# Finer x3 spill and reload by block, unrolled prologue loads and stores on the sync queue, and a reweighted interleave of APPNP tiles with node batches

A Trainium2 kernel in raw Bass, reviewed for correctness before it was run.

## The reference

~~~python
import numpy as np
import jax
import jax.numpy as jnp
def _softmax(x, axis=-1):
    return jax.nn.softmax(x, axis=axis)
def _gelu(x):
    return jax.nn.gelu(x, approximate=True)
def _silu(x):
    return jax.nn.silu(x)
def _sigmoid(x):
    return jax.nn.sigmoid(x)
def _layernorm(x, axis=-1, eps=1e-05):
    m = jnp.mean(x, axis=axis, keepdims=True)
    v = jnp.var(x, axis=axis, keepdims=True)
    return (x - m) / jnp.sqrt(v + eps)
def _scatter_add(tgt, idx, src, axis=0):
    return tgt.at[idx].add(src)
def _segment_sum(src, seg, n):
    return jax.ops.segment_sum(src, seg, n)
kernel_name = 'mk_gnn_preln_d4_gnn_r64_c60fce'
def setup_inputs(seed: int=0):
    np.random.seed(seed)
    _w = jnp.asarray
    def _rec_inputs():
        import jax
        import jax.numpy as jnp
        _gk = jax.random.key(seed)
        x = -0.0001006 + 1 * jax.random.normal(jax.random.fold_in(_gk, 1), (50000, 96), jnp.float32)
        src = jax.random.randint(jax.random.fold_in(_gk, 2), (12500,), 0, 50000, jnp.int32)
        dst = jnp.minimum((50000 * jax.random.uniform(jax.random.fold_in(_gk, 3), (12500,)) ** 2.0).astype(jnp.int32), 49999)
        _o = jnp.argsort(dst, stable=True)
        src = src[_o]
        dst = dst[_o]
        edge_attr_32 = 0.000196303 + 1.00016 * jax.random.normal(jax.random.fold_in(_gk, 12), (12500, 32), jnp.float32)
        edge_weight = jax.random.uniform(jax.random.fold_in(_gk, 14), (12500,), jnp.float32, 0.0, 0.999998)
        return (x, src, dst, edge_attr_32, edge_weight)
    x, src, dst, edge_attr_32, edge_weight = _rec_inputs()
    def _L0_gnn_setup():
        import jax, jax.numpy as jnp
        import numpy as np
        N = 50000
        E = 12500
        D = 96
        def gcn_conv(x, row, col, ew, W, b):
            n = x.shape[0]
            h = x @ W
            deg = jax.ops.segment_sum(ew, col, num_segments=n) + 1.0
            dinv = jnp.where(deg > 0, jax.lax.rsqrt(deg), 0.0)
            norm = dinv[row] * ew * dinv[col]
            agg = jax.ops.segment_sum(h[row] * norm[:, None], col, num_segments=n)
            agg = agg + h * (dinv * dinv)[:, None]
            return agg + b
        key = jax.random.key(seed)
        ks = jax.random.split(key, 8)
        x = jax.random.normal(ks[0], (N, D), dtype=jnp.float32)
        edge_index = jax.random.randint(ks[1], (2, E), 0, N, dtype=jnp.int32)
        edge_weight = jax.random.uniform(ks[2], (E,), dtype=jnp.float32)
        batch = jnp.zeros((N,), dtype=jnp.int32)
        s = 1.0 / np.sqrt(D)
        W1 = jax.random.normal(ks[3], (D, D), dtype=jnp.float32) * s
        b1 = jnp.zeros((D,), dtype=jnp.float32)
        W2 = jax.random.normal(ks[4], (D, D), dtype=jnp.float32) * s
        b2 = jnp.zeros((D,), dtype=jnp.float32)
        return {'x': x, 'edge_index': edge_index, 'edge_weight': edge_weight, 'batch': batch, 'W1': W1, 'b1': b1, 'W2': W2, 'b2': b2}
    _L0_gnn_all = _L0_gnn_setup()
    _L0_gnn_in = {k: v for k, v in _L0_gnn_all.items() if k in ('W1', 'b1', 'W2', 'b2')}
    del _L0_gnn_all
    def _L1_gnn_setup():
        import jax, jax.numpy as jnp
        import numpy as np
        N_NODES = 50000
        N_EDGES = 12500
        D_IN = 96
        D_HID = 96
        def _sage_conv(x, src, dst, Wl, b, Wr, n_nodes):
            msg = x[src]
            agg = jax.ops.segment_sum(msg, dst, num_segments=n_nodes)
            cnt = jax.ops.segment_sum(jnp.ones((src.shape[0],), x.dtype), dst, num_segments=n_nodes)
            agg = agg / jnp.maximum(cnt, 1.0)[:, None]
            return agg @ Wl.T + b + x @ Wr.T
        key = jax.random.key(seed)
        ks = jax.random.split(key, 8)
        x = jax.random.normal(ks[0], (N_NODES, D_IN), dtype=jnp.float32)
        edge_index = jax.random.randint(ks[1], (2, N_EDGES), 0, N_NODES, dtype=jnp.int64)
        s1 = 1.0 / np.sqrt(D_IN)
        s2 = 1.0 / np.sqrt(D_HID)
        W1l = jax.random.uniform(ks[2], (D_HID, D_IN), jnp.float32, -s1, s1)
        b1 = jax.random.uniform(ks[3], (D_HID,), jnp.float32, -s1, s1)
        W1r = jax.random.uniform(ks[4], (D_HID, D_IN), jnp.float32, -s1, s1)
        W2l = jax.random.uniform(ks[5], (D_HID, D_HID), jnp.float32, -s2, s2)
        b2 = jax.random.uniform(ks[6], (D_HID,), jnp.float32, -s2, s2)
        W2r = jax.random.uniform(ks[7], (D_HID, D_HID), jnp.float32, -s2, s2)
        return {'x': x, 'edge_index': edge_index, 'W1l': W1l, 'b1': b1, 'W1r': W1r, 'W2l': W2l, 'b2': b2, 'W2r': W2r}
    _L1_gnn_all = _L1_gnn_setup()
    _L1_gnn_in = {k: v for k, v in _L1_gnn_all.items() if k in ('W1l', 'b1', 'W1r', 'W2l', 'b2', 'W2r')}
    del _L1_gnn_all
    def _L2_gnn_setup():
        import jax, jax.numpy as jnp
        import numpy as np
        N, E = (50000, 12500)
        ND, ED = (96, 32)
        def _gelu(x):
            return jax.nn.gelu(x, approximate=False)
        key = jax.random.key(seed)
        ks = jax.random.split(key, 16)
        s = lambda fan_in: 1.0 / np.sqrt(fan_in)
        inp = {'x': jax.random.normal(ks[0], (N, ND), jnp.float32), 'edge_index': jax.random.randint(ks[1], (2, E), 0, N, jnp.int32), 'edge_attr': jax.random.normal(ks[2], (E, ED), jnp.float32), 'mW1': jax.random.uniform(ks[3], (ND + ED, ND), jnp.float32, -s(ND + ED), s(ND + ED)), 'mb1': jnp.zeros((ND,), jnp.float32), 'mW2': jax.random.uniform(ks[4], (ND, ND), jnp.float32, -s(ND), s(ND)), 'mb2': jnp.zeros((ND,), jnp.float32), 'gW1': jax.random.uniform(ks[5], (ND + ED, ND), jnp.float32, -s(ND + ED), s(ND + ED)), 'gb1': jnp.zeros((ND,), jnp.float32), 'gW2': jax.random.uniform(ks[6], (ND, 1), jnp.float32, -s(ND), s(ND)), 'gb2': jnp.zeros((1,), jnp.float32), 'uW1': jax.random.uniform(ks[7], (2 * ND, ND), jnp.float32, -s(2 * ND), s(2 * ND)), 'ub1': jnp.zeros((ND,), jnp.float32), 'uW2': jax.random.uniform(ks[8], (ND, ND), jnp.float32, -s(ND), s(ND)), 'ub2': jnp.zeros((ND,), jnp.float32), 'ln_g': jnp.ones((ND,), jnp.float32), 'ln_b': jnp.zeros((ND,), jnp.float32)}
        return inp
    _L2_gnn_all = _L2_gnn_setup()
    _L2_gnn_in = {k: v for k, v in _L2_gnn_all.items() if k in ('mW1', 'mb1', 'mW2', 'mb2', 'gW1', 'gb1', 'gW2', 'gb2', 'uW1', 'ub1', 'uW2', 'ub2', 'ln_g', 'ln_b')}
    del _L2_gnn_all
    def _L3_gnn_setup():
        import jax, jax.numpy as jnp
        import numpy as np
        K = 16
        ALPHA = 0.1
        key = jax.random.key(seed)
        k1, k2 = jax.random.split(key)
        N, E, D = (50000, 12500, 96)
        x = jax.random.normal(k1, (N, D), dtype=jnp.float32)
        edge_index = jax.random.randint(k2, (2, E), 0, N, dtype=jnp.int64)
        return {'x': x, 'edge_index': edge_index}
    _L3_gnn_all = _L3_gnn_setup()
    _L3_gnn_in = {k: v for k, v in _L3_gnn_all.items() if k in ()}
    del _L3_gnn_all
    return {'x': x, 'src': src, 'dst': dst, 'edge_attr_32': edge_attr_32, 'edge_weight': edge_weight, 'L0_gnn_W1': _L0_gnn_in['W1'], 'L0_gnn_b1': _L0_gnn_in['b1'], 'L0_gnn_W2': _L0_gnn_in['W2'], 'L0_gnn_b2': _L0_gnn_in['b2'], 'L1_gnn_W1l': _L1_gnn_in['W1l'], 'L1_gnn_b1': _L1_gnn_in['b1'], 'L1_gnn_W1r': _L1_gnn_in['W1r'], 'L1_gnn_W2l': _L1_gnn_in['W2l'], 'L1_gnn_b2': _L1_gnn_in['b2'], 'L1_gnn_W2r': _L1_gnn_in['W2r'], 'L2_gnn_mW1': _L2_gnn_in['mW1'], 'L2_gnn_mb1': _L2_gnn_in['mb1'], 'L2_gnn_mW2': _L2_gnn_in['mW2'], 'L2_gnn_mb2': _L2_gnn_in['mb2'], 'L2_gnn_gW1': _L2_gnn_in['gW1'], 'L2_gnn_gb1': _L2_gnn_in['gb1'], 'L2_gnn_gW2': _L2_gnn_in['gW2'], 'L2_gnn_gb2': _L2_gnn_in['gb2'], 'L2_gnn_uW1': _L2_gnn_in['uW1'], 'L2_gnn_ub1': _L2_gnn_in['ub1'], 'L2_gnn_uW2': _L2_gnn_in['uW2'], 'L2_gnn_ub2': _L2_gnn_in['ub2'], 'L2_gnn_ln_g': _L2_gnn_in['ln_g'], 'L2_gnn_ln_b': _L2_gnn_in['ln_b']}
def reference(x, src, dst, edge_attr_32, edge_weight, L0_gnn_W1, L0_gnn_b1, L0_gnn_W2, L0_gnn_b2, L1_gnn_W1l, L1_gnn_b1, L1_gnn_W1r, L1_gnn_W2l, L1_gnn_b2, L1_gnn_W2r, L2_gnn_mW1, L2_gnn_mb1, L2_gnn_mW2, L2_gnn_mb2, L2_gnn_gW1, L2_gnn_gb1, L2_gnn_gW2, L2_gnn_gb2, L2_gnn_uW1, L2_gnn_ub1, L2_gnn_uW2, L2_gnn_ub2, L2_gnn_ln_g, L2_gnn_ln_b):
    import jax
    import jax.numpy as jnp
    def _L0_gnn_ref(x, edge_index, edge_weight, batch, W1, b1, W2, b2):
        import jax, jax.numpy as jnp
        import numpy as np
        N = 50000
        E = 12500
        D = 96
        def gcn_conv(x, row, col, ew, W, b):
            n = x.shape[0]
            h = x @ W
            deg = jax.ops.segment_sum(ew, col, num_segments=n) + 1.0
            dinv = jnp.where(deg > 0, jax.lax.rsqrt(deg), 0.0)
            norm = dinv[row] * ew * dinv[col]
            agg = jax.ops.segment_sum(h[row] * norm[:, None], col, num_segments=n)
            agg = agg + h * (dinv * dinv)[:, None]
            return agg + b
        row, col = (edge_index[0], edge_index[1])
        h = jax.nn.relu(gcn_conv(x, row, col, edge_weight, W1, b1))
        h = jax.nn.relu(gcn_conv(h, row, col, edge_weight, W2, b2))
        return h
    def _L1_gnn_ref(x, edge_index, W1l, b1, W1r, W2l, b2, W2r):
        import jax, jax.numpy as jnp
        import numpy as np
        N_NODES = 50000
        N_EDGES = 12500
        D_IN = 96
        D_HID = 96
        def _sage_conv(x, src, dst, Wl, b, Wr, n_nodes):
            msg = x[src]
            agg = jax.ops.segment_sum(msg, dst, num_segments=n_nodes)
            cnt = jax.ops.segment_sum(jnp.ones((src.shape[0],), x.dtype), dst, num_segments=n_nodes)
            agg = agg / jnp.maximum(cnt, 1.0)[:, None]
            return agg @ Wl.T + b + x @ Wr.T
        src, dst = (edge_index[0], edge_index[1])
        n = x.shape[0]
        h = _sage_conv(x, src, dst, W1l, b1, W1r, n)
        h = jax.nn.elu(h)
        h = _sage_conv(h, src, dst, W2l, b2, W2r, n)
        return h
    def _L2_gnn_ref(x, edge_index, edge_attr, mW1, mb1, mW2, mb2, gW1, gb1, gW2, gb2, uW1, ub1, uW2, ub2, ln_g, ln_b):
        import jax, jax.numpy as jnp
        import numpy as np
        N, E = (50000, 12500)
        ND, ED = (96, 32)
        def _gelu(x):
            return jax.nn.gelu(x, approximate=False)
        src, dst = (edge_index[0], edge_index[1])
        edge_input = jnp.concatenate([x[src], edge_attr], axis=-1)
        messages = _gelu(edge_input @ mW1 + mb1) @ mW2 + mb2
        gates = jax.nn.sigmoid(_gelu(edge_input @ gW1 + gb1) @ gW2 + gb2)
        aggregated = jax.ops.segment_sum(messages * gates, dst, num_segments=x.shape[0])
        combined = jnp.concatenate([x, aggregated], axis=-1)
        update = _gelu(combined @ uW1 + ub1) @ uW2 + ub2
        h = x + update
        mu = jnp.mean(h, axis=-1, keepdims=True)
        var = jnp.mean(jnp.square(h - mu), axis=-1, keepdims=True)
        return (h - mu) * jax.lax.rsqrt(var + 1e-05) * ln_g + ln_b
    def _L3_gnn_ref(x, edge_index):
        import jax, jax.numpy as jnp
        import numpy as np
        K = 16
        ALPHA = 0.1
        N = x.shape[0]
        loop = jnp.arange(N, dtype=edge_index.dtype)
        row = jnp.concatenate([edge_index[0], loop])
        col = jnp.concatenate([edge_index[1], loop])
        deg = jax.ops.segment_sum(jnp.ones_like(col, dtype=x.dtype), col, num_segments=N)
        deg_inv_sqrt = jnp.where(deg > 0, jax.lax.rsqrt(jnp.maximum(deg, 1e-30)), 0.0)
        norm = (deg_inv_sqrt[row] * deg_inv_sqrt[col])[:, None]
        h = x
        for _ in range(K):
            h_neighbors = jax.ops.segment_sum(norm * h[row], col, num_segments=N)
            h = (1.0 - ALPHA) * h_neighbors + ALPHA * x
        return h
    edge_index = jnp.stack([src, dst])
    batch0 = jnp.zeros((50000,), jnp.int32)
    h = jnp.maximum(_layernorm(x, axis=-1), 0.0)
    x = x + _L0_gnn_ref(h, edge_index, edge_weight, batch0, L0_gnn_W1, L0_gnn_b1, L0_gnn_W2, L0_gnn_b2)
    h = jnp.maximum(_layernorm(x, axis=-1), 0.0)
    x = x + _L1_gnn_ref(h, edge_index, L1_gnn_W1l, L1_gnn_b1, L1_gnn_W1r, L1_gnn_W2l, L1_gnn_b2, L1_gnn_W2r)
    h = jnp.maximum(_layernorm(x, axis=-1), 0.0)
    x = x + _L2_gnn_ref(h, edge_index, edge_attr_32, L2_gnn_mW1, L2_gnn_mb1, L2_gnn_mW2, L2_gnn_mb2, L2_gnn_gW1, L2_gnn_gb1, L2_gnn_gW2, L2_gnn_gb2, L2_gnn_uW1, L2_gnn_ub1, L2_gnn_uW2, L2_gnn_ub2, L2_gnn_ln_g, L2_gnn_ln_b)
    h = jnp.maximum(_layernorm(x, axis=-1), 0.0)
    x = x + _L3_gnn_ref(h, edge_index)
    return x
_drawn_inputs = setup_inputs
def setup_inputs(seed=0):
    import zlib
    import numpy as np
    out = dict(_drawn_inputs(seed))
    spreads = {'L0_gnn_b1': (0.0, 0.1),
     'L0_gnn_b2': (0.0, 0.1),
     'L2_gnn_mb1': (0.0, 2.0),
     'L2_gnn_mb2': (0.0, 2.0),
     'L2_gnn_gb1': (0.0, 2.0),
     'L2_gnn_ub1': (0.0, 0.314),
     'L2_gnn_ub2': (0.0, 0.1),
     'L2_gnn_ln_g': (1.0, 0.2),
     'L2_gnn_ln_b': (0.0, 0.1)}
    factors = {'edge_attr_32': 8.0,
     'L2_gnn_mW1': 8.0,
     'L2_gnn_mW2': 8.0,
     'L2_gnn_gW1': 8.0,
     'L2_gnn_gW2': 8.0}
    for name, (base, spread) in spreads.items():
        noise = np.random.default_rng([zlib.crc32(name.encode()), seed]).standard_normal(out[name].shape)
        drawn = base * np.exp(spread * noise) if base else spread * noise
        out[name] = jnp.asarray(drawn.astype(out[name].dtype))
    for name, factor in factors.items():
        out[name] = (out[name] * factor).astype(out[name].dtype)
    return out
~~~

## The kernel before

This version passed the check below.

Parts that the change does not touch are left out, as marked.

~~~python
import concourse.bass as bass
from concourse import mybir
from contextlib import ExitStack
F32 = mybir.dt.float32
I32 = mybir.dt.int32
ALU = mybir.AluOpType
ACT = mybir.ActivationFunctionType
P = 125
F = 96
FE = 32
NN = 50000
NE = 12500
T = NE // P
KT = 20
CH = 4
NC = KT // CH
EB = T // KT
NB = NN // P // KT
SLOTS = 20
STEPS = 16
ALPHA = 0.1
EPS = 1e-5
FAR = float(1 << 20)
WN = ["W1", "W2", "WR1", "WL1", "WR2", "WL2", "MW1", "MW2", "GW1", "UA", "UB", "UW2"]
WC = {n: i * F for i, n in enumerate(WN)}
GW2 = len(WN) * F
BC = {n: GW2 + 1 + i for i, n in enumerate(["b1", "s1", "mb", "gb", "ub"])}
WCOLS = GW2 + 6
ED = ["src", "dst", "nxt", "prv"]
def gnn_kernel(nc, x, edges, ew, dst_rows, attr, wts, lnp, ident_in, place, out):
    ctx = ExitStack()
    with ctx:
        def sb(name, shape, dt=F32):
            return ctx.enter_context(nc.sbuf_tensor(name, shape, dt))
        def sem(name):
            return ctx.enter_context(nc.semaphore(name))
        def dram(name, shape):
            return nc.dram_tensor(name, shape, F32).ap()
        V, A, PE = nc.vector, nc.scalar, nc.tensor
        EQ = sb("EQ", [P, T, P])
        XD = sb("XD", [P, T, F])
        HD = sb("HD", [P, T, F])
        M = sb("M", [P, SLOTS, F + FE])
        LX = [sb(f"LX{i}", [P, KT, F]) for i in range(2)]
        LH = [sb(f"LH{i}", [P, KT, F]) for i in range(2)]
        R = M[:].rearrange("p s f -> p (s f)")[:, 0:KT * F].rearrange("p (k f) -> p k f", k=KT)
        HT = sb("HT", [F + 1, 3, CH * P])
        UT = sb("UT", [F + 1, 3, CH * P])
        TE = sb("TE", [128, 2, CH * P])
        TR = sb("TR", [F, 2, CH * P])
        W = sb("W", [128, WCOLS])
        LNG = sb("LNG", [P, 2 * F])
# ... lines 53 to 75 left out
        SB = 25
        def spread(b):
            return HD[:].rearrange("p t f -> p (t f)")[:, b % 3 * SB * P:(b % 3 + 1) * SB * P]
        PT = [ctx.enter_context(nc.psum_tensor(f"PT{i}", [128, 512], F32)) for i in range(2)]
        PA = [ctx.enter_context(nc.psum_tensor(f"PA{i}", [128, 512], F32)) for i in range(2)]
        PB = [ctx.enter_context(nc.psum_tensor(f"PB{i}", [128, 512], F32)) for i in range(2)]
        PS = [ctx.enter_context(nc.psum_tensor(f"PS{i}", [128, 512], F32)) for i in range(2)]
# ... lines 83 to 85 left out
        tabS = [t[NE:2 * NE, :].rearrange("(p t) f -> p t f", t=T) for t in tab]
        x3 = dram("x3", [NE, F]).rearrange("(p t) f -> p t f", t=T)
        xb = x.rearrange("(b p k) f -> b p k f", p=P, k=KT)
        ob = out.rearrange("(b p k) f -> b p k f", p=P, k=KT)
        s_const = sem("s_const")
        s_bc = [sem(f"s_bc{b}") for b in range(T // SB)]
# ... lines 92 to 100 left out
        s_xd = sem("s_xd")
        s_xl = [sem(f"s_xl{i}") for i in range(2)]
        s_hl = [sem(f"s_hl{i}") for i in range(2)]
        s_bn = sem("s_bn")
        s_ln = sem("s_ln")
        s_xb = sem("s_xb")
        s_norm = sem("s_norm")
        s_tp = sem("s_tp")
        s_tev = sem("s_tev")
        s_a = sem("s_a")
        s_aev = sem("s_aev")
        s_eh = sem("s_eh")
        s_elu = sem("s_elu")
        s_b = sem("s_b")
        s_bev = sem("s_bev")
        s_fin = sem("s_fin")
        s_row = sem("s_row")
        s_rst = sem("s_rst")
        s_m0 = [sem(f"s_m0{i}") for i in range(NC)]
        s_attr = [sem(f"s_attr{i}") for i in range(NC)]
        s_g = [sem(f"s_g{i}") for i in range(SLOTS)]
        s_turn = sem("s_turn")
        s_sc = sem("s_sc")
        s_msg = sem("s_msg")
        s_seg = sem("s_seg")
        s_agg = sem("s_agg")
        s_hd = sem("s_hd")
        s_gate = sem("s_gate")
        s_gu = sem("s_gu")
        s_tb = sem("s_tb")
        s_x3r = sem("s_x3r")
        s_x3 = sem("s_x3")
        s_res = sem("s_res")
        s_out = sem("s_out")
        block = ctx.enter_context(nc.Block())
        def lane_rows(view, b):
            return view[bass.ds(b, 1)].rearrange("o p k f -> (o p) k f")
        def w(name, k=F):
            return W[0:k, WC[name]:WC[name] + F]
        def bias(name):
            return W[0:F, BC[name]:BC[name] + 1]
        PRE = NB // 2 - STEPS // 2
        S_CHUNKS = EB * 3 * NC
        N_CHUNKS = PRE * 2 * 3 * NC
        S_ROWS = EB * 2 * NC
        S_NORM = EB * 5 * NC
        S_STAT, N_STAT = EB * 5, PRE * 2 * 5
        NORM_D = S_NORM + PRE * 10 * NC
        NORM_N = NORM_D + 5 * EB
        LN_OPS = 18
        class Count:
            def __init__(self):
                self.t = self.a = self.b = self.e = self.stat = self.norm = 0
                self.v = self.fin = self.row = self.xg0 = 0
        class Fixed:
            def __init__(self, reg, first, pair=0):
                self.reg, self.first, self.pair = reg, first, pair
            def __call__(self, per, base):
                return base if self.reg is None else self.reg * per + base
        A_D = S_CHUNKS + N_CHUNKS
        B_D = S_CHUNKS + S_ROWS + N_CHUNKS
        LAGS = {"g1": 0, "g2": 0, "s1": 0, "s2": 0, "l2": 3}
        STAGES = list(LAGS)
        DC = T // CH
        def plan():
# ... lines 166 to 168 left out
            for g in STAGES:
                lag = LAGS[g]
                last = 2 if g in ("g2", "s2") else 3
                for s in range(DC + lag + last + 1):
# ... lines 173 to 199 left out
                    if g == "l2" and msg < DC:
                        no[g, "tm", msg] = t
                        t += 1
            return no, used_t, used_a, t, a, b
        no, used_t, used_a, T_N, A_N, B_N = plan()
        def slots(g):
            lag, last = LAGS[g], 2 if g in ("g2", "s2") else 3
            ok = lambda c: c if 0 <= c < DC else None
            for s in range(DC + lag + last + 1):
                m = g == "l2"
                yield (ok(s - lag), ok(s - lag - 1), ok(s - lag - 2) if last == 3 else None, ok(s - lag - last),
                       ok(s) if m else None, ok(s - 1) if m else None, ok(s - 2) if m else None)
        NO_SLOT = (None,) * 7
        GATE = CH * F
        def slots_after(g):
            before = NO_SLOT
            for now in slots(g):
                yield now, before
                before = now
            yield NO_SLOT, before
        def b_end(kind, nl, b0, step, lane, i):
            hid = 2 if kind == "S" else 1
            n = [0, hid * nl, 2 * hid * nl][step] * NC
            return b0 + n + (lane * NC + i + 1) * (hid if step < 2 else 1)
        def ut_free(kind, nl, b0, step, lane, i):
            if i >= 3:
                return b_end(kind, nl, b0, step, lane, i - 3)
            q = step * nl + lane - 1
            return b0 - 2 + i if q < 0 else b_end(kind, nl, b0, q // nl, q % nl, i + 2)
        PAIRS = [[0, 1], [2, 3], [4]]
        def seg(rnd, t):
            return rnd * T + t
        N_SLOTS = 6 * (NC + 2)
        HALF, PAUSE = 28, 3
        LEAD, END, TAIL = 6, 38, 22
        def tiles_by(k):
            k = min(k, N_SLOTS - 1)
            if k < HALF + PAUSE:
                return min(T, LEAD + (T - LEAD) * (k + 1) // HALF)
            return T + (T - END - TAIL) * (k + 1 - HALF - PAUSE) // (N_SLOTS - HALF - PAUSE)
        @block.sync
        def _(sp):
            sp.dma_start(W[:], wts).then_inc(s_const, 16)
            sp.dma_start(ident[:], ident_in).then_inc(s_const, 16)
            sp.dma_start(plc[:], place).then_inc(s_const, 16)
            sp.dma_start(ei[:], edges.rearrange("j p t -> p j t")).then_inc(s_const, 16)
            sp.dma_start(dg[:], ew).then_inc(s_const, 16)
            sp.dma_start(LNG[:], lnp.partition_broadcast(P)).then_inc(s_const, 16)
            for b in range(T // SB):
                if b >= 3:
                    sp.wait_ge(s_eq, b - 2)
                sp.dma_start(spread(b).bitcast(I32),
                             dst_rows[b * SB * P:(b + 1) * SB * P].partition_broadcast(P)).then_inc(s_bc[b], 16)
            sp.wait_ge(s_zero, 1)
            nm = nmap.rearrange("(p k) j -> p (k j)", p=P)
            for k in range(2):
                sp.dma_start(nm[:, k * 400:(k + 1) * 400], LH[0][:, 0:5, :].rearrange("p k f -> p (k f)")[:, 0:400])\
                    .then_inc(s_mapz, 16)
            def s_store(k, b, lane):
                sp.dma_start(tabS[k][:, b * KT:(b + 1) * KT, :], LH[lane][:]).then_inc(s_hl[lane], 16)
            norm = fin = row = 0
            for pair in PAIRS:
                n0 = norm
                for step in range(3):
                    for lane, b in enumerate(pair):
                        base = n0 + (step * len(pair) + lane) * NC
                        sp.wait_ge(s_norm, base + NC)
                        s_store([0, 2, 4][step], b, lane)
                        if step < 2:
                            row += 1
                            sp.wait_ge(s_row, row)
                            sp.dma_start(tabS[[1, 3][step]][:, b * KT:(b + 1) * KT, :], R).then_inc(s_rst, 16)
                for lane, b in enumerate(pair):
                    base = n0 + (4 * len(pair) + lane) * NC
                    sp.wait_ge(s_norm, base + NC)
                    s_store(5, b, lane)
                    s_store(6, b, lane)
                norm = n0 + 5 * len(pair) * NC
            def n_load(lane, b, fin):
                sp.wait_ge(s_fin, fin)
                sp.dma_start(LX[lane][:], lane_rows(xb, b)).then_inc(s_xl[lane], 16)
            def n_store(lane, b, fin):
                sp.wait_ge(s_fin, fin)
                sp.dma_start(lane_rows(ob, b), LH[lane][:]).then_inc(s_hl[lane], 16)
            sp.wait_ge(s_fin, EB)
            with sp.Fori(0, PRE) as r:
                for lane in range(2):
                    n_load(lane, r * 2 + (NB - 2 * PRE + lane), r * 2 + (EB - 1 + lane))
                for lane in range(2):
                    n_store(lane, r * 2 + (NB - 2 * PRE + lane), r * 2 + (EB + lane + 1))
            sp.wait_ge(s_hl[0], 16 * (5 * 3 + PRE))
            sp.wait_ge(s_hl[1], 16 * (5 * 2 + PRE))
            sp.wait_ge(s_rst, 16 * 2 * EB)
            def first_messages(c):
                k = c % NC * CH
                if c >= NC:
                    sp.wait_ge(s_seg, seg(1, (c - NC + 1) * CH))
                sp.dma_start(M[:, k:k + CH, 0:F], tabS[0][:, c * CH:(c + 1) * CH, :]).then_inc(s_m0[c % NC], 16)
            for c in range(2 * NC):
                first_messages(c)
            for k in range(1, 5):
                for b in range(EB):
                    if k in (1, 3):
                        sp.wait_ge(s_hd, (k // 2) * EB + b + 1)
                    else:
                        sp.wait_ge(s_norm, NORM_D + (k // 2) * EB + b + 1)
                    sp.dma_start(tabD[k][:, b * KT:(b + 1) * KT, :], HD[:, b * KT:(b + 1) * KT, :])\
                        .then_inc(s_tb, 16)
                    if k == 1 and b + 2 < EB:
                        for c in range((b + 2) * NC, (b + 3) * NC):
                            first_messages(c)
            for c in range(DC):
                k = c % NC * CH
                sp.wait_ge(s_seg, seg(5, (c - NC + 1) * CH))
                sp.dma_start(M[:, k:k + CH, F:F + FE], attr[:, c * CH:(c + 1) * CH, :]).then_inc(s_attr[c % NC], 16)
            for b in range(EB):
                sp.wait_ge(s_hd, 2 * EB + b + 1)
                sp.dma_start(tabD[5][:, b * KT:(b + 1) * KT, :], HD[:, b * KT:(b + 1) * KT, :])\
                    .then_inc(s_tb, 16)
            sp.wait_ge(s_x3r, 1)
            sp.dma_start(x3, XD[:]).then_inc(s_x3, 16)
            sp.wait_ge(s_tp, T_N)
            for lane in range(2):
                n_load(lane, lane, EB + 2 * PRE)
            with sp.Fori(0, STEPS // 2) as r:
                for i in range(2):
                    for b in range(EB):
                        if (i, b) == (1, EB - 1):
                            for lane in range(2):
                                n_store(lane, r * 2 + lane, r * 2 + (EB + 2 * PRE + lane + 1))
                                sp.dma_start(LX[lane][:], lane_rows(xb, r * 2 + (2 + lane)))\
                                    .then_inc(s_xl[lane], 16)
                        sp.wait_ge(s_hd, r * (2 * EB) + (3 * EB + i * EB + b + 1))
                        sp.dma_start(tabD[6 - i][:, b * KT:(b + 1) * KT, :], HD[:, b * KT:(b + 1) * KT, :])\
                            .then_inc(s_tb, 16)
            sp.wait_ge(s_seg, seg(6 + STEPS, 0))
            sp.wait_ge(s_hd, (3 + STEPS) * EB)
            sp.wait_ge(s_tb, 16 * (5 + STEPS) * EB)
            sp.dma_start(XD[:], x3).then_inc(s_x3, 16)
            sp.wait_ge(s_x3, 32)
            for lane in range(2):
                sp.wait_ge(s_xl[lane], 16 * (NB // 2 + 1))
                sp.wait_ge(s_hl[lane], 16 * (5 * (3 - lane) + NB // 2))
            sp.wait_ge(s_out, 16 * T)
        @block.gpsimd
        def _(gp):
            gp.wait_ge(s_const, 96)
            def source_rows(pair):
                for lane, b in enumerate(pair):
                    if b >= 2:
                        gp.wait_ge(s_fin, b - 1)
                    for k in range(KT):
                        t = b * KT + k
                        gp.indirect_dma_start(LX[lane][:, k, :], None, x,
                                              bass.IndirectOffsetOnAxis(ei[:, 0, t:t + 1], 0))\
                            .then_inc(s_xg[lane], 16)
            def source_map(t0, t1):
                for t in range(t0, t1):
                    gp.indirect_dma_start(mg[:, t, :], None, nmap,
                                          bass.IndirectOffsetOnAxis(ei[:, 0, t:t + 1], 0))\
                        .then_inc(s_mapg, 16)
            source_rows(PAIRS[0])
            for t in range(T):
                gp.indirect_dma_start(XD[:, t, :], None, x,
                                      bass.IndirectOffsetOnAxis(ei[:, 1, t:t + 1], 0)).then_inc(s_xd, 16)
            gp.wait_ge(s_deg, 1)
            gp.wait_ge(s_mapz, 32)
            for t in range(T):
# ... lines 368 to 375 left out
            def gather(table, rnd, reg=None, between=None):
                for t in range(T):
                    if t % CH == 0:
# ... lines 379 to 381 left out
                        gp.wait_ge(s_seg, n if reg is None else reg * (2 * T) + n)
                        gp.sem_inc(s_turn, 1)
                    gp.indirect_dma_start(M[:, t % SLOTS, 0:F], None, table,
                                          bass.IndirectOffsetOnAxis(sidx[:, t:t + 1], 0))\
                        .then_inc(s_g[t % SLOTS], 16)
            def add_ln_b(lane, r, n0):
                gp.wait_ge(s_norm, r * (10 * NC) + (n0 + (4 + lane + 1) * NC))
                nc.gpsimd.tensor_tensor(LX[lane][:], LX[lane][:],
                                        LNG[:, F:2 * F].unsqueeze(1).broadcast_to([P, KT, F]),
                                        ALU.add).then_inc(s_xb, 1)
            def finish(lane, r, n0):
                gp.wait_ge(s_norm, r * (10 * NC) + (n0 + (8 + lane + 1) * NC))
                nc.gpsimd.tensor_tensor(LH[lane][:], LX[lane][:], LH[lane][:], ALU.add).then_inc(s_fin, 1)
            with gp.Fori(0, PRE) as r:
                for lane in range(2):
                    add_ln_b(lane, r, S_NORM)
# ... lines 398 to 404 left out
            for lane in range(2):
                k = tiles_by((3 + lane) * (NC + 2) + NC - 1 + 3)
                place_n[-(-(k + 4) // CH) * CH] = lane
            with gp.Fori(0, STEPS // 2) as r:
                for i in range(2):
                    gp.wait_ge(s_tb, r * (2 * 16 * EB) + 16 * EB * (5 + i))
                    gp.sem_inc(s_turn, 1)
                    def node_sums(t):
                        if i * T + t in place_n:
# ... lines 414 to 424 left out
        def landed(g, t):
            return 16 * (g * (T // SLOTS) + t // SLOTS + 1)
        @block.scalar
        def _(act):
# ... lines 429 to 434 left out
            def steps(r0, kind, lanes, batch):
                t0, a0, st0, f0 = c.t, c.a, c.stat, c.fin
                nl = len(lanes)
                for step in range(3):
                    for lane in lanes:
                        q = step * nl + lane
                        X, H = LX[lane], LH[lane]
                        if step < 2:
                            act.wait_ge(s_ln, r0(LN_OPS * 5 * nl, LN_OPS * (st0 + q + 1)))
                            if kind == "S" and (batch[lane] >= 2 or step > 0):
                                act.wait_ge(s_hl[lane], 16 * (5 * (batch[lane] // 2) + step))
                            if kind == "N" and step == 0:
                                act.wait_ge(s_hl[lane], r0(16, 16 * (5 * (3 - lane) + r0.pair)))
                        for i in range(NC + 2):
                            if i < NC and step < 2:
# ... lines 450 to 462 left out
                for j, func in ((3, ACT.Identity), (4, ACT.Relu)):
                    for lane in lanes:
                        st = j * nl + lane
                        act.wait_ge(s_ln, r0(LN_OPS * 5 * nl, LN_OPS * (st0 + st + 1)))
                        src = LH[lane] if j == 3 else LX[lane]
                        for i in range(NC):
                            norm(src, LH[lane], i, func, (st0 + st) % 2)
            def a_evac(n, func, bname, r0, per, e, eper, free):
                act.wait_ge(s_a, r0(per, n + 1))
# ... lines 472 to 487 left out
            for i, pair in enumerate(PAIRS):
# ... lines 489 to 493 left out
                c.stat += 5 * len(pair)
            with act.Fori(0, PRE) as r:
                steps(Fixed(r, False), "N", range(2), None)
            c.t += N_CHUNKS
            c.a += N_CHUNKS
            c.e += PRE * 2 * NC
            c.stat += N_STAT
            one = Fixed(None, False)
            def d_norm(b, func=ACT.Relu, X=XD):
                n = c.stat - S_STAT - N_STAT
                act.wait_ge(s_ln, LN_OPS * (c.stat + 1))
# ... lines 505 to 570 left out
            c.t, c.a, c.b = T_N, A_N, B_N
            with act.Fori(0, STEPS // 2) as r:
                steps(Fixed(r, False, PRE), "N", range(2), None)
        @block.tensor
        def _(pe):
# ... lines 576 to 582 left out
            for t in range(T):
                segsum(0, t, dg[:, t, :], 2)
            def trans(n, r0, per, rows, width=F):
                if not (r0.first and n < 2):
                    pe.wait_ge(s_tev, r0(per, n - 1))
                for k in range(CH):
                    last = PE.transpose(PT[n % 2][0:width, k * P:(k + 1) * P], rows(k), ident[:])
                last.then_inc(s_tp, 1)
            def rows_out(n, r0, per, parts, cols=F):
# ... lines 592 to 597 left out
                last.then_inc(s_b, 1)
                return last
            def steps(r0, kind, lanes, sums=None):
                nl = len(lanes)
# ... lines 602 to 608 left out
                for step in range(3):
                    for lane in lanes:
                        q = step * nl + lane
                        st = c.norm + q * NC
                        for i in range(NC + 2):
                            k_ = q * (NC + 2) + i
                            if i < NC:
                                pe.wait_ge(s_norm, r0(5 * nl * NC, st + i + 1))
                                trans(c.t + q * NC + i, r0, per, lambda k: LH[lane][:, i * CH + k, :])
                            between(k_, 1)
                            if 1 <= i <= NC:
# ... lines 620 to 647 left out
            for i, pair in enumerate(PAIRS):
# ... lines 649 to 653 left out
                c.norm += 5 * NC * nl
            with pe.Fori(0, PRE) as r:
                steps(Fixed(r, False), "N", range(2))
            c.b += N_CHUNKS - 6 * NC
            c.e += PRE * 2 * NC
            one = Fixed(None, False)
            def d_t(g, kind, ch):
# ... lines 661 to 668 left out
                else:
                    pe.wait_ge(s_agg, STAGES.index(g) * DC + ch + 1)
                    trans(no[g, kind, ch], one, 0, lambda k: LX[b % 2][:, i * CH + k, :])
            def d_a(n, parts):
                pe.wait_ge(s_aev, n - 1)
# ... lines 674 to 677 left out
            def ring(buf, n, h):
                return lambda k: buf[0:h, n % 3, k * P:(k + 1) * P]
            for g in STAGES:
                if g in ("s1", "l2"):
# ... lines 682 to 737 left out
            c.e += DC
            with pe.Fori(0, STEPS // 2) as r:
                summed = 0
                def sums(n):
# ... lines 742 to 748 left out
        def _(dve):
# ... lines 750 to 807 left out
            def elu(e, u, r0, eper, uper, free):
# ... lines 809 to 812 left out
                else:
                    dve.wait_ge(s_b, r0(uper, free))
                V.tensor_scalar(TE[0:F, e % 2, :], TE[0:F, e % 2, :], 1.0, -1.0, ALU.min, ALU.add)\
                    .then_inc(s_eh, 1)
                dve.wait_ge(s_eh, r0(eper, e + 1))
                V.tensor_tensor(UT[0:F, u % 3, :], TE[0:F, e % 2, :], TR[:, e % 2, :], ALU.add).then_inc(s_elu, 1)
            def pb(n, cols=F):
                return PB[n % 2][0:P, 0:CH * cols].rearrange("p (k f) -> p k f", k=CH)
            def affine(X, H, shift, beat=None):
                gb = [LNG[:, j * F:(j + 1) * F].unsqueeze(1).broadcast_to([P, KT, F]) for j in range(2)]
# ... lines 823 to 835 left out
            V.memset(HT[F:F + 1, :, :], 1.0)
            V.memset(LH[0][:, 0:5, :], 0.0).then_inc(s_zero, 1)
            V.memset(UT[F:F + 1, :, :], 1.0).then_inc(s_init, 1)
            dve.wait_ge(s_const, 96)
# ... lines 840 to 885 left out
            def b_use(n, r0, per, kind, X, H, i, to=None):
# ... lines 887 to 898 left out
                op.then_inc(s_bev, 1)
                return op
            def steps(r0, kind, lanes, batch, row0, sums=None):
                nl = len(lanes)
# ... lines 903 to 911 left out
                def norm3(lane, beat=None):
                    X, H, slot = LX[lane], LH[lane], (c.stat + 2 * nl + lane) % 2
                    if kind == "S":
                        dve.wait_ge(s_hl[lane], 16 * (5 * (batch[lane] // 2) + 2))
                    dve.wait_ge(s_ln, r0(lnper * LN_OPS, LN_OPS * (c.stat + 2 * nl + lane + 1)))
                    for k in range(KT):
# ... lines 918 to 926 left out
                for lane in lanes:
                    if kind == "S":
                        dve.wait_ge(s_xg[lane], 16 * KT * (batch[lane] // 2 + 1))
                    else:
                        dve.wait_ge(s_xl[lane], r0(16, 16 * (r0.pair + 1)))
                    for i in range(NC):
                        other = (0, c.stat) if lane == 1 else None
                        bn_chunk(LX[lane], lane, i, r0, lnper, other, 4 * i if i < 4 else 16, 4 if i < 4 else 2)
                        if sums is not None and lane == 1:
                            sums(LEAD * (i + 1) // NC)
                    if nl == 1:
                        ln_rest(0, 0)
                for step in range(3):
                    for lane in lanes:
                        q = step * nl + lane
                        X, H = LX[lane], LH[lane]
# ... lines 943 to 946 left out
                        if kind == "S" and step == 2:
                            dve.wait_ge(s_hl[lane], 16 * (5 * (batch[lane] // 2) + 3))
                        for i in range(NC + 1):
                            k_ = q * (NC + 2) + i
# ... lines 951 to 956 left out
                            if i == 0 and nl == 2 and step == 0 and lane == 0:
                                ln_rest(1, 1, 0, LEAD, n0)
                            if i >= 1:
                                if hidden:
# ... lines 961 to 984 left out
                def end_beat(n):
                    nonlocal end
                    end += n
                    if sums is not None:
                        sums(2 * T - TAIL - END + min(end, END))
                if nl == 2:
                    ln_rest(7, 1, 0, 2 * T - TAIL - END, 2 * T - TAIL - END + 4)
                    end = 4
                for lane in lanes:
                    X, H = LX[lane], LH[lane]
# ... lines 995 to 1002 left out
                    if lane == nl - 1:
                        ln_rest(4 * nl + lane, lane, 0, 2 * T - TAIL - 4, 2 * T - TAIL)
                if kind == "S":
                    for lane in lanes:
                        dve.wait_ge(s_norm, c.norm + (4 * nl + lane + 1) * NC)
                        dve.sem_inc(s_fin, 1)
                c.b = b
                return row
            row = 0
            for i, pair in enumerate(PAIRS):
# ... lines 1013 to 1018 left out
                if i == 1:
                    dve.wait_ge(s_mapg, 16 * T)
                    has, own = ef[:, 3, :], ef[:, 2, :]
                    V.tensor_scalar(has, mg[:, :, 0], 1.0, None, ALU.min)
                    V.tensor_scalar(own, slot1, -1.0, -float(NE), ALU.mult, ALU.add)
                    dve.drain()
# ... lines 1025 to 1034 left out
                    V.tensor_copy(sidx[:], own).then_inc(s_slot, 1)
            with dve.Fori(0, PRE) as r:
                steps(Fixed(r, False), "N", range(2), None, 0)
            c.b += N_CHUNKS - 6 * NC
            c.a += N_CHUNKS
            c.e += PRE * 2 * NC
            c.stat += N_STAT
            one = Fixed(None, False)
            LN_D = S_STAT + N_STAT
# ... lines 1044 to 1053 left out
            def conv_tile(g, t):
# ... lines 1055 to 1061 left out
                def leave(t):
                    src, dest = PS[t % 2][0:P, 0:F], LX[t // KT % 2][:, t % KT, :]
                    if outscale is None:
                        op = V.tensor_copy(dest, src)
# ... lines 1066 to 1087 left out
            for b in range(EB):
                d_ln(XD, b)
            dve.wait_ge(s_norm, NORM_D + EB)
            CONV = {
# ... lines 1092 to 1097 left out
            for g in STAGES:
                for (seg_c, *_), (_, _, a_c, b_c, _, _, bm) in slots_after(g):
# ... lines 1100 to 1106 left out
                        dve.drain()
                        for k in range(CH):
                            last = V.tensor_scalar(M[:, k0 + k, 0:F], pb(n)[:, k, :], gate[:, k0 + k:k0 + k + 1],
                                                   None, ALU.mult)
                        last.then_inc(s_bev, 1)
                        dve.drain().then_inc(s_gu, 1)
                    seg_tile(0)
                    if b_c is not None:
                        b, i = b_c // NC, b_c % NC
                        rows = slice(b * KT, (b + 1) * KT)
                        b_use(no[g, "b", b_c], one, 0, {"g1": "row", "g2": "relu", "s1": "row", "s2": "add",
                                                        "l2": "hid"}[g], XD[:, rows, :], HD[:, rows, :], i,
                              HD[:, rows, :])
                        if i == NC - 1 and g in ("g1", "s1"):
                            dve.drain().then_inc(s_hd, 1)
                    seg_tile(1)
                    if g == "s1" and a_c is not None:
                        elu(c.e + a_c, no[g, "a", a_c], one, 0, 0, None)
                    seg_tile(2)
                    if b_c is not None and i == NC - 1:
                        if g in ("g2", "s2"):
                            dve.drain()
                            d_ln(XD, b)
                        elif g == "l2":
                            if b >= 1:
                                dve.wait_ge(s_norm, NORM_D + 3 * EB + 2 * (b - 1) + 1)
                                prev = slice((b - 1) * KT, b * KT)
                                affine(XD[:, prev, :], HD[:, prev, :], True)
                                d_ln(XD, b - 1)
                            else:
                                dve.drain()
                            d_ln(HD, b)
                    seg_tile(3)
            dve.wait_ge(s_norm, NORM_D + 5 * EB - 1)
            prev = slice((EB - 1) * KT, EB * KT)
            affine(XD[:, prev, :], HD[:, prev, :], True)
            d_ln(XD, EB - 1)
            dve.wait_ge(s_norm, NORM_D + 5 * EB)
            for b in range(EB):
                hs = HD[:, b * KT:(b + 1) * KT, :]
                V.tensor_tensor(hs, hs, dw[:, 1, b * KT:(b + 1) * KT].unsqueeze(2).broadcast_to([P, KT, F]), ALU.mult)\
                    .then_inc(s_hd, 1)
            dve.drain().then_inc(s_x3r, 1)
            dve.wait_ge(s_x3, 16)
            V.tensor_scalar(XD[:], HD[:], ALPHA, None, ALU.mult)
            dve.drain()
            c.a, c.b, c.norm = A_N, B_N, NORM_N
            c.e += DC
            with dve.Fori(0, STEPS // 2) as r:
                summed = 0
                def appnp_tile(i, t):
                    def own(t):
                        dve.wait_ge(s_g[t % SLOTS], r * (2 * 16 * (T // SLOTS)) + landed(4 + i, t))
                        V.scalar_tensor_tensor(out=M[:, t % SLOTS, 0:F], in0=HD[:, t, :], scalar=rep[:, t:t + 1],
                                               in1=M[:, t % SLOTS, 0:F], op0=ALU.mult, op1=ALU.add)
                    def leave(t):
                        op = V.scalar_tensor_tensor(out=HD[:, t, :], in0=PS[t % 2][0:P, 0:F], scalar=asc[:, t:t + 1],
                                                    in1=XD[:, t, :], op0=ALU.mult, op1=ALU.add)
                        if t % KT == KT - 1:
                            op.then_inc(s_hd, 1)
                    m = M[:, t % SLOTS, 0:F]
                    if t == 0:
                        own(0)
                    if t + 1 < T:
                        own(t + 1)
                    if t == 0:
                        dve.drain()
                        V.tensor_scalar(m, m, 1.0, None, ALU.mult).then_inc(s_msg, 1)
                    else:
                        dve.wait_ge(s_seg, r * (2 * T) + seg(6 + i, t))
                        V.scalar_tensor_tensor(out=m, in0=PS[(t - 1) % 2][0:P, 0:F], scalar=carry[:, t:t + 1], in1=m,
                                               op0=ALU.mult, op1=ALU.add).then_inc(s_msg, 1)
                        leave(t - 1)
                    if t == T - 1:
                        dve.wait_ge(s_seg, r * (2 * T) + (seg(6 + i, t) + 1))
                        leave(t)
                def sums(n):
                    nonlocal summed
                    for u in range(summed, n):
                        appnp_tile(u // T, u % T)
                    summed = max(n, summed)
                steps(Fixed(r, False, PRE), "N", range(2), None, 0, sums)
                sums(2 * T)
            dve.wait_ge(s_x3, 32)
            for t in range(T):
                last = V.scalar_tensor_tensor(out=HD[:, t, :], in0=HD[:, t, :], scalar=sqd[:, t:t + 1], in1=XD[:, t, :],
                                              op0=ALU.mult, op1=ALU.add)
                if t % KT == KT - 1:
                    last.then_inc(s_res, 1)
def kernel(**inputs):
    import numpy as np
    import concourse.bacc as bacc
    from concourse.bass_utils import run_bass_kernel_spmd as run
    a = {k: np.asarray(v) for k, v in inputs.items()}
    def tiles(v):
        v = v.reshape((T, P) + v.shape[1:]).copy()
        v[1::2] = v[1::2, ::-1]
        return np.ascontiguousarray(np.swapaxes(v, 0, 1))
    src, dst = a["src"], a["dst"]
    no = np.full(1, -1, dst.dtype)
    nxt, prv = np.concatenate([dst[1:], no]), np.concatenate([no, dst[:-1]])
    wts = np.zeros((128, WCOLS), np.float32)
    def put(name, m, b=None):
        wts[0:m.shape[0], WC[name]:WC[name] + F] = m
        if b is not None:
            wts[F, WC[name]:WC[name] + F] = b
    put("W1", a["L0_gnn_W1"])
    put("W2", a["L0_gnn_W2"], a["L0_gnn_b2"])
    put("WR1", a["L1_gnn_W1r"].T)
    put("WL1", a["L1_gnn_W1l"].T)
    put("WR2", a["L1_gnn_W2r"].T, a["L1_gnn_b2"])
    put("WL2", a["L1_gnn_W2l"].T)
    put("MW1", a["L2_gnn_mW1"])
    put("MW2", a["L2_gnn_mW2"], a["L2_gnn_mb2"])
# ... lines 1221 to 1244 left out
    args = [nc.dram_tensor(f"in_{k}", v.shape, mybir.dt.from_np(v.dtype), kind="ExternalInput").ap()
            for k, v in arrays.items()]
    args.append(nc.dram_tensor("out", (NN, F), F32, kind="ExternalOutput").ap())
    gnn_kernel(nc, *args)
    r = run(nc, [{f"in_{k}": v for k, v in arrays.items()}], core_ids=[0])
    return r.results[0]["out"]
~~~

## The change

The change removes waiting around the node-batch prologue and the x3 spill. The sync engine unrolls the PRE loop and issues each lane's next load right after that lane's store. x3 is written to DRAM in five blocks as each block's layer output is finished, and read back in five blocks with one semaphore each, so the final residual can start on the first block. The APPNP tile schedule gives fewer tiles to the first three slots of each seven-slot pass and moves the pause between the two propagation steps.

~~~diff
--- before.py
+++ after.py
@@ -129,8 +129,9 @@
         s_gu = sem("s_gu")
         s_tb = sem("s_tb")
         s_x3r = sem("s_x3r")
         s_x3 = sem("s_x3")
+        s_x3l = [sem(f"s_x3l{b}") for b in range(EB)]
         s_res = sem("s_res")
         s_out = sem("s_out")
         block = ctx.enter_context(nc.Block())
         def lane_rows(view, b):
@@ -229,15 +230,16 @@
         PAIRS = [[0, 1], [2, 3], [4]]
         def seg(rnd, t):
             return rnd * T + t
         N_SLOTS = 6 * (NC + 2)
-        HALF, PAUSE = 28, 3
-        LEAD, END, TAIL = 6, 38, 22
+        HALF, PAUSE = 31, 2
+        LEAD, END, TAIL = 6, 40, 22
+        SHARE = [(6, 6, 3)[k % (NC + 2)] if k % (NC + 2) < 3 else 10 for k in range(N_SLOTS)]
         def tiles_by(k):
             k = min(k, N_SLOTS - 1)
             if k < HALF + PAUSE:
-                return min(T, LEAD + (T - LEAD) * (k + 1) // HALF)
-            return T + (T - END - TAIL) * (k + 1 - HALF - PAUSE) // (N_SLOTS - HALF - PAUSE)
+                return LEAD + (T - LEAD) * sum(SHARE[:min(k + 1, HALF)]) // sum(SHARE[:HALF])
+            return T + (T - END - TAIL) * sum(SHARE[HALF + PAUSE:k + 1]) // sum(SHARE[HALF + PAUSE:])
         @block.sync
         def _(sp):
             sp.dma_start(W[:], wts).then_inc(s_const, 16)
             sp.dma_start(ident[:], ident_in).then_inc(s_const, 16)
@@ -276,18 +278,20 @@
                     s_store(6, b, lane)
                 norm = n0 + 5 * len(pair) * NC
             def n_load(lane, b, fin):
                 sp.wait_ge(s_fin, fin)
-                sp.dma_start(LX[lane][:], lane_rows(xb, b)).then_inc(s_xl[lane], 16)
+                sp.dma_start(LX[lane][:], xb[b]).then_inc(s_xl[lane], 16)
             def n_store(lane, b, fin):
                 sp.wait_ge(s_fin, fin)
-                sp.dma_start(lane_rows(ob, b), LH[lane][:]).then_inc(s_hl[lane], 16)
-            sp.wait_ge(s_fin, EB)
-            with sp.Fori(0, PRE) as r:
+                rows = ob[b] if isinstance(b, int) else lane_rows(ob, b)
+                sp.dma_start(rows, LH[lane][:]).then_inc(s_hl[lane], 16)
+            for lane in range(2):
+                n_load(lane, NB - 2 * PRE + lane, EB - 1 + lane)
+            for r in range(PRE):
                 for lane in range(2):
-                    n_load(lane, r * 2 + (NB - 2 * PRE + lane), r * 2 + (EB - 1 + lane))
-                for lane in range(2):
-                    n_store(lane, r * 2 + (NB - 2 * PRE + lane), r * 2 + (EB + lane + 1))
+                    n_store(lane, NB - 2 * PRE + 2 * r + lane, EB + 2 * r + lane + 1)
+                    if r + 1 < PRE:
+                        n_load(lane, NB - 2 * PRE + 2 * r + 2 + lane, EB + 2 * r + lane + 1)
             sp.wait_ge(s_hl[0], 16 * (5 * 3 + PRE))
             sp.wait_ge(s_hl[1], 16 * (5 * 2 + PRE))
             sp.wait_ge(s_rst, 16 * 2 * EB)
             def first_messages(c):
@@ -312,13 +316,14 @@
                 k = c % NC * CH
                 sp.wait_ge(s_seg, seg(5, (c - NC + 1) * CH))
                 sp.dma_start(M[:, k:k + CH, F:F + FE], attr[:, c * CH:(c + 1) * CH, :]).then_inc(s_attr[c % NC], 16)
             for b in range(EB):
+                sp.wait_ge(s_x3r, b + 1)
+                sp.dma_start(x3[:, b * KT:(b + 1) * KT, :], XD[:, b * KT:(b + 1) * KT, :]).then_inc(s_x3, 16)
+            for b in range(EB):
                 sp.wait_ge(s_hd, 2 * EB + b + 1)
                 sp.dma_start(tabD[5][:, b * KT:(b + 1) * KT, :], HD[:, b * KT:(b + 1) * KT, :])\
                     .then_inc(s_tb, 16)
-            sp.wait_ge(s_x3r, 1)
-            sp.dma_start(x3, XD[:]).then_inc(s_x3, 16)
             sp.wait_ge(s_tp, T_N)
             for lane in range(2):
                 n_load(lane, lane, EB + 2 * PRE)
             with sp.Fori(0, STEPS // 2) as r:
@@ -334,10 +339,12 @@
                             .then_inc(s_tb, 16)
             sp.wait_ge(s_seg, seg(6 + STEPS, 0))
             sp.wait_ge(s_hd, (3 + STEPS) * EB)
             sp.wait_ge(s_tb, 16 * (5 + STEPS) * EB)
-            sp.dma_start(XD[:], x3).then_inc(s_x3, 16)
-            sp.wait_ge(s_x3, 32)
+            for b in range(EB):
+                sp.dma_start(XD[:, b * KT:(b + 1) * KT, :], x3[:, b * KT:(b + 1) * KT, :]).then_inc(s_x3l[b], 16)
+            for b in range(EB):
+                sp.wait_ge(s_x3l[b], 16)
             for lane in range(2):
                 sp.wait_ge(s_xl[lane], 16 * (NB // 2 + 1))
                 sp.wait_ge(s_hl[lane], 16 * (5 * (3 - lane) + NB // 2))
             sp.wait_ge(s_out, 16 * T)
@@ -1131,24 +1138,26 @@
                             if b >= 1:
                                 dve.wait_ge(s_norm, NORM_D + 3 * EB + 2 * (b - 1) + 1)
                                 prev = slice((b - 1) * KT, b * KT)
                                 affine(XD[:, prev, :], HD[:, prev, :], True)
+                                dve.sem_inc(s_x3r, 1)
                                 d_ln(XD, b - 1)
                             else:
                                 dve.drain()
                             d_ln(HD, b)
                     seg_tile(3)
             dve.wait_ge(s_norm, NORM_D + 5 * EB - 1)
             prev = slice((EB - 1) * KT, EB * KT)
             affine(XD[:, prev, :], HD[:, prev, :], True)
+            dve.sem_inc(s_x3r, 1)
             d_ln(XD, EB - 1)
             dve.wait_ge(s_norm, NORM_D + 5 * EB)
             for b in range(EB):
                 hs = HD[:, b * KT:(b + 1) * KT, :]
                 V.tensor_tensor(hs, hs, dw[:, 1, b * KT:(b + 1) * KT].unsqueeze(2).broadcast_to([P, KT, F]), ALU.mult)\
                     .then_inc(s_hd, 1)
-            dve.drain().then_inc(s_x3r, 1)
-            dve.wait_ge(s_x3, 16)
+            dve.drain()
+            dve.wait_ge(s_x3, 16 * EB)
             V.tensor_scalar(XD[:], HD[:], ALPHA, None, ALU.mult)
             dve.drain()
             c.a, c.b, c.norm = A_N, B_N, NORM_N
             c.e += DC
@@ -1186,10 +1195,11 @@
                         appnp_tile(u // T, u % T)
                     summed = max(n, summed)
                 steps(Fixed(r, False, PRE), "N", range(2), None, 0, sums)
                 sums(2 * T)
-            dve.wait_ge(s_x3, 32)
             for t in range(T):
+                if t % KT == 0:
+                    dve.wait_ge(s_x3l[t // KT], 16)
                 last = V.scalar_tensor_tensor(out=HD[:, t, :], in0=HD[:, t, :], scalar=sqd[:, t:t + 1], in1=XD[:, t, :],
                                               op0=ALU.mult, op1=ALU.add)
                 if t % KT == KT - 1:
                     last.then_inc(s_res, 1)
~~~

## The check

The check is the build for the chip, then a run in the instruction-level simulator with its race detector on. The run must end, and the outputs must be finite and agree with the reference within bounds. The ways it can end:

A. it passes
B. a data race: two accesses to the same memory (SBUF, PSUM or DRAM) that nothing orders, a PSUM bank conflict among them
C. a semaphore race: a wait that different increments can meet, or an increment or clear that is not ordered with a wait and can change what the wait sees
D. deadlock or hang: instructions wait on each other for ever, whether the build finds the cycle, the simulator stops, or the run times out
E. NaN or inf turns up in an output or on the way
F. wrong values: finite, but they differ from the reference by more than the check allows
G. a read of memory that was never written or still holds another tile's data, or an access out of bounds
H. the build refuses the kernel: no space, an operand or instruction that the hardware rules do not allow, or a check of the builder such as low-precision accumulation
I. the chip stops the program with an error

## The review, before the run

Sizes: T=100, KT=20, NC=5, EB=5, NB=20, PRE=2, N_SLOTS=42.

**Early load of LX[0].** The barrier `sp.wait_ge(s_fin, EB)` is gone, and lane 0's first load waits only for s_fin >= 4. Batch 4 also lives in LX[0], so this looks like an overwrite.
- The sync queue has already passed `sp.wait_ge(s_norm, base + NC)` for pair [4]. There n0=100 and base=120, so the wait is for 125, which is S_NORM.
- All of batch 4's normalisations out of LX[0] have then finished. They in turn waited on s_ln from the vector engine.
- Lane 1 still waits for 5. Safe.

**Unrolled PRE loop.** First loads are batches 16 and 17.
- At r=0 the stores wait for s_fin 6 and 7, and the loads of 18 and 19 wait for the same values, as before. At r=1 the stores wait for 8 and 9.
- Each lane gets two loads and two stores, so the `16 * (5 * 3 + PRE)` and `NB // 2 + 1` totals still match.
- `n_load` is called only with Python ints, so `xb[b]` is static. `n_store` keeps `lane_rows` for the register case.

**x3 spill.** s_x3r gets four increments in the l2 loop (b=1..4, for blocks 0..3) and one after it, against waits of 1..5.
- Nothing writes block b-1 of XD between its `affine` and `V.tensor_scalar(XD[:], HD[:], ALPHA...)`. That write waits for `16 * EB` = 80, the sum of all five stores. The Trainium skill's DMA page says only a full count proves landing, and 80 is the full count.
- The attr loads precede these waits in the queue and do not depend on them. The fifth s_x3r increment precedes the s_hd increments, so there is no cycle.
- The increment is a bare `dve.sem_inc(s_x3r, 1)`. The skill's PSUM page warns that a sequencer increment does not signal completion of earlier engine work, so `affine` must end in a drain or a wait that covers its writes. Its body is not shown.
- The old code ran `d_ln(XD, b - 1)` directly after `affine`, while the `g2`/`s2` branch and the `l2` branch at b=0 put `dve.drain()` before `d_ln`. That strongly implies a trailing drain.

**Reload.** All five loads follow the waits on s_seg, s_hd and the full s_tb.
- Each s_x3l[b] therefore carries the end of the XD reads, the HD table stores and the last HD writes.
- The x3 stores are ordered before the loads through the vector engine's wait on 80 and its later s_hd increments.
- Each semaphore gets one DMA of 16. The sync queue waits for every one at the end.

**Tile schedule.** The first-half weight is 235.
- tiles_by gives 8 at slot 0, then 94, 96, 98 and 100 at slots 27 to 30, and 100 through slot 32.
- The second half has weight 75: 105 at 33, 110 at 34, 113 at 35, 138 at 41. This equals 2T-TAIL-END=138. It is monotone, and k=-1 still gives LEAD.
- place_n keys move from 104 and 124 to 100 and 120. Both are multiples of CH.
- Key 100 is the second gather's t=0. The first 100 gathers are already issued, and lane 0's third normalisation needs at most about 96 tiles. Key 120 covers 113 plus lookahead.
- s_xb should be needed only by the closing affine, near tile 138, after both keys.

**PE against vector order.** PE's segment sum t needs s_msg from the vector engine, and vector tile t+1 needs that sum back.
- Slots 28 to 30 now hold tiles where they used to pause, and late slots hold five or six rather than three or four.
- Slot 28 waits for lane 0's third normalisation, which the `(3 + lane) * (NC + 2) + NC - 1` formula places in the previous pass. Lane 1's matching slot 35 already carried tiles in the passing version.
- Both sides appear to follow tiles_by, so group sizes change but not their order.

Operands, PSUM banks and numerics are unchanged. Five more semaphores fit.

Least trusted: the new tile counts inside interleave code that is not shown, then the drain at the end of `affine`.

A 81%, B 6%, C 2%, D 7%, E 0.5%, F 1.5%, G 0.5%, H 1%, I 0.5%.
Forecast: A.

## The result

The version passed the check.

## An earlier try

An earlier version of this change failed with a data race:

~~~text
RaceCondition: Single-core race (core 0)
READ(HD) without proper synchronization with prior op WRITE(HD) which is DVE instruction #5013, but this READ is only synchronized with DVE instructions through #5012.
Prior Instruction I-23942 : DVE TensorTensor wait:S[s_norm]>=250 out=[dt.float32@HD_set:[[9600, 125], [1, 1920]]] in=[dt.float32@HD_set:[[9600, 125], [1, 1920]], dt.float32@dw_set+100:[[200, 125], [1, 20], [0, 96]]] op=AluOpType.mult  update:S[s_hd]++1
Current Instruction I-23948 : DVE TensorScalarPtr wait:S[s_x3]>=80 out=[dt.float32@XD_set:[[9600, 125], [1, 9600]]] in=[dt.float32@HD_set:[[9600, 125], [1, 9600]], 0.1] op0=AluOpType.mult reverse0=False op1=AluOpType.bypass reverse1=False apply_transpose=False is_tensor_scalar_addr=False is_scalar_tensor_tensor=False is_tensor_tensor_scan=False negate_second_output=False 
~~~

From that version to this one:

~~~diff
--- before.py
+++ after.py
@@ -1149,18 +1149,19 @@
             prev = slice((EB - 1) * KT, EB * KT)
             affine(XD[:, prev, :], HD[:, prev, :], True)
             dve.sem_inc(s_x3r, 1)
             d_ln(XD, EB - 1)
             dve.wait_ge(s_norm, NORM_D + 5 * EB)
             for b in range(EB):
                 hs = HD[:, b * KT:(b + 1) * KT, :]
                 V.tensor_tensor(hs, hs, dw[:, 1, b * KT:(b + 1) * KT].unsqueeze(2).broadcast_to([P, KT, F]), ALU.mult)\
                     .then_inc(s_hd, 1)
+            dve.drain()
             dve.wait_ge(s_x3, 16 * EB)
             V.tensor_scalar(XD[:], HD[:], ALPHA, None, ALU.mult)
             dve.drain()
             c.a, c.b, c.norm = A_N, B_N, NORM_N
             c.e += DC
             with dve.Fori(0, STEPS // 2) as r:
                 summed = 0
                 def appnp_tile(i, t):
                     def own(t):
~~~

## Which parts matter

Each of these was run through the same check:

- the change without its part at lines 280 to 316 (from `sp.dma_start(LX[lane][:], lane_rows(xb, b)).then_inc(s_xl[lane], 16)`) of the kernel before: deadlocked ("DeadlockException: Deadlock detected! / simulate(): machine quiescent with 10 timeline(s) still parked — deadlock: /   core 0 I-14390: parked on DeviceAcquire { device: Engine { engine: PE, component: WAIT_STAGE }, role: OTHER, parts: DeviceParts { mask: 65535, mode: 0 } }")
- the change without its part at lines 319 to 339 (from `sp.wait_ge(s_x3r, 1)`) of the kernel before: failed with a data race ("RaceCondition: Single-core race (core 0) / READ(XD) without proper synchronization with prior op WRITE(XD) which is DVE instruction #5018, but this READ is only synchronized with DVE instructions through #5017. The current op is SDMA packets on HWDGE queue of SP (qSPDynamicHW) engines 0,1,2,3,4 (#135 on engine 0). / Prior Instruction I-23943 : DVE TensorScalarPtr wait:S[s_x3]>=80 out=[dt.float32@XD_set:[[9600, 125], [1, 9600]]] in=[dt.float32@HD_set:[[9600, 125], [1, 9600]], 0.1] op0=AluOpType.mult reverse0=False op1=AluOpType.bypass reverse1=False apply")
- the change without its part at lines 1149 to 1192 (from `dve.drain().then_inc(s_x3r, 1)`) of the kernel before: failed with a semaphore race ("SemaphoreRace: DVE (I-23949) waits for semaphore $175 s_x3 >= 16, which can be met by SP (I-286) (incremented it to 16) and also by SP (I-294) (incremented it to 80): on hardware the wait may pass after either.")

## Why

**HD before the rescale of XD.** The old line `dve.drain().then_inc(s_x3r, 1)` did two jobs: it told the sync queue to spill x3, and it closed the five `V.tensor_tensor(hs, hs, ...)` writes of HD before the vector engine read HD again. The new signal comes earlier, right after each `affine`, so the second job needs its own line, the bare `dve.drain()`. The wait that follows cannot do it. The fifth `dve.sem_inc(s_x3r, 1)` stands before the multiplies, so `dve.wait_ge(s_x3, 16 * EB)` says nothing about them.

The earlier try lacked only that drain and failed with a data race. The write it names has offset `dw_set+100` and starts at the beginning of HD, which is `dw[:, 1, 0:20]`, block 0. The read was ordered only through #5012, the instruction before that write (#5013), so even the first multiply was not covered. Putting the drain back is the whole difference to the version that passed.

**XD under the spill.** Five stores read XD, one block each, and `V.tensor_scalar(XD[:], HD[:], ALPHA, None, ALU.mult)` overwrites all of it. The wait for 16 * 5 = 80 is the sum of all five. With the closing part left at its old form, the wait for 16 became a semaphore race: the tool says it can be met by the increment to 16 and also by the one to 80. Nothing here orders the completions of the five stores, so a smaller count does not tell which of them have landed. The reload needs a result per block, so it has five semaphores, `s_x3l[b]`, with one DMA each.

With lines 319 to 339 left old, the five stores raise s_x3 to 80 while the old `sp.dma_start(x3, XD[:])` still follows the tabD[5] stores. No wait in front of it, `s_x3r >= 1` included, concerns the rewrite of XD. The vector engine passes at 80 and rewrites XD, and the tool reports that DMA reading XD against that write.

**Stores and waits are one unit.** The part at lines 280 to 316 holds both the unrolled PRE loop and the new store loop. Without it nothing increments s_x3, so the vector engine's wait for 80, placed before its last `Fori`, can never end. That is enough for the deadlock seen. The tool text names a parked PE and not this wait, and the run does not test the PRE loop by itself.

**Start of a block's spill.** The signal is a bare `dve.sem_inc(s_x3r, 1)` after `affine`. It is sound if `affine` ends with its writes complete. Those lines are left out; the clean race check on the passing version supports it.

**PRE loop.** Lane 0's first load now waits for s_fin >= 4, with batch 4 also in LX[0]. The sync queue has already passed `sp.wait_ge(s_norm, base + NC)` at 120 + 5 = 125, after the last read of that buffer for batch 4 in the printed code. Each lane's later loads wait for the s_fin count that `finish` raises after reading LX.

**Reload of XD.** It follows `sp.wait_ge(s_hd, (3 + STEPS) * EB)`, which is 95 = 10 + 5 + 80. The last increments sit on the `leave` operations that read XD.

**Tile schedule.** tiles_by stays monotone, meets 100 at slot 30 and 138 = 2T - TAIL - END at slot 41. No run isolates this part, and much of the interleave is left out. That it ends rests on the pass alone.

## On a chip

The pass leaves open whether the bare `dve.drain()` and the bare `dve.sem_inc(s_x3r, 1)` after `affine` order the data on silicon as they do in the simulator. The Trainium skill's VectorE page reports stale same-engine reads when no semaphore stands between two consecutive operations, and its PSUM page says a drain waits for the engine to go idle. That supports the drain, while the end of `affine` rests on lines that are left out; whether the change is faster is not shown.

## The review in hindsight

The forecast was right, and the step that carried most weight was the s_x3 count: "That write waits for `16 * EB` = 80, the sum of all five stores." The run with the old wait for 16 failed with a semaphore race, which shows that the smaller count would not do.

There is a real gap. The review never mentions the bare `dve.drain()` between the five HD multiplies and the `V.tensor_scalar` that reads HD, which is exactly where the earlier try failed. It followed XD through the spill but did not ask what else the removed `dve.drain().then_inc(s_x3r, 1)` had been ordering. Three printed lines would have shown it: the multiplies write HD, the rescale reads HD, and the last s_x3r increment now precedes the multiplies. The place of least trust went to the tile counts and then to the end of `affine`, and neither is where any shown variant broke on its own.

## What to carry to other kernels

When a signal is moved earlier, list everything the old signalling line ordered, including accesses on its own engine to other buffers. Here the drain still had to stand where the signal used to be.
When one transfer is split into several on one semaphore, wait for the full total, or give each transfer its own semaphore if a consumer wants them one at a time. Change stores, waits and counts together: each of the three partial versions run here failed, in three different ways.
